# A change to a kernel

A Trainium2 kernel in raw Bass. Each change is traced through the code before it is run; then its result is given, and at the end why.

## The inputs

From the reference program:

~~~python
kernel_name = 'mk_macaron_d2_jaxref_r8_a78b52'
~~~

The reference program's inputs, by name, type and shape:

~~~text
L0_attn_x: float32 [16, 256, 128]
L0_attn_qkv_w: float32 [384, 128]
L0_attn_qkv_b: float32 [384]
L0_attn_out_w: float32 [128, 128]
L0_attn_out_b: float32 [128]
L0_ffn_wqkv: float32 [2, 128, 1536]
L0_ffn_q_scale: float32 [2, 64]
L0_ffn_k_scale: float32 [2, 64]
L0_ffn_wo: float32 [2, 512, 128]
L0_ffn_ln_g: float32 [2, 128]
L0_ffn_ln_b: float32 [2, 128]
L0_ffn_w1: float32 [2, 128, 682]
L0_ffn_b1: float32 [2, 682]
L0_ffn_w2: float32 [2, 341, 128]
L0_ffn_b2: float32 [2, 128]
L1_attn_qkv_weight: float32 [384, 128]
L1_attn_proj_weight: float32 [128, 128]
L1_attn_proj_bias: float32 [128]
L1_ffn_wr: float32 [128, 8]
L1_ffn_br: float32 [8]
L1_ffn_w1: float32 [8, 128, 512]
L1_ffn_b1: float32 [8, 512]
L1_ffn_w2: float32 [8, 512, 128]
L1_ffn_b2: float32 [8, 128]
~~~

## The kernel

This version passes the check below. Parts that the changes do not touch are left out, as marked.

~~~python
from contextlib import ExitStack
import numpy as np
import concourse.bass as bass
from concourse import mybir
F32 = mybir.dt.float32
F32R = mybir.dt.float32r
BF16 = mybir.dt.bfloat16
ALU = mybir.AluOpType
ACT = mybir.ActivationFunctionType
AX = mybir.AxisListType.X
SEQS, T, D = 16, 256, 128
LANES = 2
TURNS = SEQS // LANES
TILES = T // 128
P = 128
HEADS, DH, WIN = 8, 64, 64
INNER = HEADS * DH
HID = int(D * 4 * 2 / 3)
HC = 3
DEPTH = 2
QK_SCALE = 8.0
ST_HEADS = ((0, 2), (1, 3), (0, 2, 4, 6), (4, 6), (5, 7), (1, 3, 5, 7))
J0W, J1W = 192, 128
JW = J0W + J1W
AH, ADH = 16, 8
SLOT = 32
O_TILE = (AH - 1) * (ADH + 1) + P
ROW_POS, ROW_ONE, ROW_MHI, ROW_MLO = 24, 25, 26, 27
NE, EF = 8, 512
EC = EF // P
LH = 32
LDH = D // LH
EPS = 1e-5
MASKED = -1e30
LN_SET = "natural_log_exp_and_others"
LN_RATE = dict(x_in=1, mean_ready=1, centered=1, squared=1, var_ready=1, log_var=1, rstd=1, normed=1)
LAYER_RATE = dict(
    h_hi=2, h_lo=2, qk_ready=1, qk_sb=1, v_ready=1, v_sb=1, sq_sb=1, ss=1, ss_max=1, ln_ss=1, rnorm=1,
    t_cos=1, t_sin=1, t_sum=1, qk_rot=1, qkT_ready=1, qT_sb=1, kT_sb=1, q_bf=1, k_bf=1, s_ready=3, s_max=3,
    m_hi=1, m_lo=1, mT_ready=1, mT_sb=1, st_ready=6, p_sb=6, o_ready=1, o_rec=1, o_sb=1, oT_ready=1,
    oT_hi=1, oT_lo=1, proj_ready=1, resid=1, up_ready=1, gelu_sb=1, u_sb=1, u_hi=1, u_lo=1, down_ready=1,
    resid2=1)
def ffn_rates():
    r = {k: v * DEPTH for k, v in LAYER_RATE.items()}
    for k, v in LN_RATE.items():
        r[k] = v * (1 + DEPTH)
    r["x_in"] = 1
    r["x_out"] = 1
    return r
ATTN_RATE = LN_RATE | dict(
    h_hi=1, h_lo=1, qk_ready=1, t_cos=2, qT_sb=2, qk_rot=2, v_ready=1, v_sb=1, s_ready=4, s_max=4, m_hi=1, m_lo=1,
    mT_ready=1, mT_sb=1, st_ready=AH, p_sb=AH, o_ready=AH, o_rec=1, o_sb=1, oT_ready=1, oT_hi=1, oT_lo=1,
    proj_ready=1, x_out=1)
MOE_RATE = LN_RATE | dict(
    h_hi=1, h_lo=1, qk_ready=1, ss=1, ss_max=1, t_cos=1, t_sin=1, t_sum=1, qk_rot=1, qkT_ready=1, mT_sb=1,
    mT_ready=1, up_ready=NE, gelu_sb=NE, u_hi=NE, u_lo=NE, down_ready=NE, u_sb=NE + 1, oT_ready=1, x_out=1)
LIN_RATE = LN_RATE | dict(
    h_hi=1, h_lo=1, qk_ready=1, v_ready=1, qT_sb=1, v_sb=1, s_ready=1, m_hi=1, m_lo=1, o_ready=1,
    t_sum=1, o_rec=1, o_sb=1, oT_hi=1, oT_lo=1, proj_ready=1, x_out=1)
PHASES = [("ffn", ffn_rates()), ("attn", ATTN_RATE), ("ffn", ffn_rates()),
          ("moe", MOE_RATE), ("lin", LIN_RATE), ("moe", MOE_RATE)]
def shape_constants():
# ... lines 63 to 102 left out
    order = np.tile(np.arange(NE, 0, -1), (P, TILES))
# ... lines 104 to 112 left out
def build(nc, io, at):
    ctx = ExitStack()
    with ctx:
        def sb(name, shape, dt=F32, on=ctx):
            return on.enter_context(nc.sbuf_tensor(name, shape, dt))
        def sem(name):
            return ctx.enter_context(nc.semaphore(name))
        lanes = range(LANES)
        R = [ctx.enter_context(nc.psum_tensor(f"psum{L}", [P, 4, 512], F32)) for L in lanes]
        X = sb("x_all", [P, SEQS, T])
        Xl = [sb(f"x{L}", [P, T]) for L in lanes]
        Y = [sb(f"y{L}", [P, T + 1]) for L in lanes]
# ... lines 125 to 129 left out
        A = [w[:, 0:2048] for w in work]
        B = [w[:, 2048:4096] for w in work]
        C = [w[:, 4096:6144] for w in work]
# ... lines 133 to 136 left out
        PT = [w[:, 2048:2048 + HEADS * JW].rearrange("p (h i) -> p h i", h=HEADS) for w in work]
        q_par = [(w[:, 0:1024].rearrange("p (c t) -> p c t", c=4), w[:, 4608:5632].rearrange("p (c t) -> p c t", c=4))
                 for w in work]
        O = [w[:, 0:TILES * INNER] for w in work]
        U = [w[:, 2048:2048 + HC * T].rearrange("p (c t) -> p c t", c=HC) for w in work]
        G = [w[:, 2816:2816 + HC * T].rearrange("p (c t) -> p c t", c=HC) for w in work]
# ... lines 143 to 152 left out
        parity = sb("parity", [P, 2])
# ... lines 154 to 166 left out
        b1 = sb("b1", [P, DEPTH, 2 * HC])
# ... lines 168 to 172 left out
        AW = 4 * P * 2 + 2 * P
        LW = 4 * P
        FW = 3 * INNER + 4 * P + 2 * HC * P + HC * P
        aw_hi, aw_lo = sb("attn_w_hi", [P, AW], F32R), sb("attn_w_lo", [P, AW], F32R)
        N_STAGE = at["slope_eye"][1]
# ... lines 178 to 185 left out
        with ExitStack() as ffn_only:
# ... lines 187 to 190 left out
            V = [w[:, 0:TILES * HEADS * (DH + 1)].rearrange("p (t h d) -> p t h d", t=TILES, h=HEADS) for w in Vw]
# ... lines 192 to 203 left out
        S = {name: [sem(f"{name}{L}") for L in lanes] for name in sorted(set().union(*[r for _, r in PHASES]))}
# ... lines 205 to 209 left out
        def counter(ph, turn):
            base = {n: sum(r.get(n, 0) for _, r in PHASES[:ph]) * TURNS for n in S}
            base["x_out"] += 1
            rate = PHASES[ph][1]
            def value(name, k=1):
                return turn * rate[name] + (base[name] + k)
            return value
        def st_task(L, k):
            hs = ST_HEADS[k]
            lo, hi, w = (J0W, JW, J1W) if len(hs) == 4 else (0, J0W, J0W)
            return (PT[L][:, hs[0]:hs[-1] + 1:2, lo:hi],
                    R[L][:, k % 4, 0:len(hs) * w].rearrange("p (h i) -> p h i", h=len(hs)))
        def APT(L, t):
            return C[L][:, (t % 4) * 512:(t % 4 + 1) * 512]
        def AV(L):
            return Vw[L][:, 0:TILES * AH * (ADH + 1)]\
                .rearrange("p (t h d) -> p t h d", t=TILES, h=AH)
        def EG(L):
            return A[L][:, 0:EC * T].rearrange("p (c t) -> p c t", c=EC)
        def ffn_turns(engine, ph, outer, slot):
            def body(turn, follows):
                v = counter(ph, turn)
                nxt = lambda name, k=1: v(name, k + PHASES[ph][1][name])
                ahead = [(L, ph, nxt, turn + 1) if follows else None for L in lanes]
                slot((1, 0, v, turn), (0, 0, v, turn), None)
                slot((0, 1, v, turn), (1, 0, v, turn), None)
                slot((1, 1, v, turn), (0, 1, v, turn), ahead[0])
                slot((0, 0, nxt, turn + 1) if follows else None, (1, 1, v, turn), ahead[1])
# ... lines 238 to 246 left out
        N_C = 8 + 12
        N_SMALL = 26
# ... lines 249 to 280 left out
            def load(dst, src):
                nonlocal n
                n += 1
                eng.dma_start(dst, src, allow_slow_non_contiguous=True).then_inc(small_loaded, 16)
# ... lines 285 to 305 left out
        def const(name):
            return io["consts"][:, at[name][0]:at[name][1]]
        @block_.gpsimd
        def _(pool):
            for l in range(DEPTH):
                pool.memset(raw_rest[l], 0.0).then_inc(pads, 1)
            pool.memset(b1[:, :, :], 0.0).then_inc(pads, 1)
            pool.wait_ge(pads, 3)
            load_small(pool)
# ... lines 315 to 321 left out
            def ffn(ph):
                with pool.Fori(0, TURNS) as turn:
                    v = counter(ph, turn)
                    for l in range(DEPTH):
                        for L in lanes:
# ... lines 327 to 330 left out
                            for g in range(4):
                                for s in range(2):
                                    o_, i_ = slice(32 * s, 32 * s + 32), slice(32 - 32 * s, 64 - 32 * s)
                                    last = pool.tensor_tensor(
                                        b[:, g, :, o_], a[:, g, :, i_],
                                        t[:, g, o_].unsqueeze(1).to_broadcast([P, HEADS, 32]), ALU.mult)
                            last.then_inc(S["t_sin"][L], 1)
            ffn(0)
            ffn(2)
        @block_.scalar
        def _(act):
            def ln_stages(v, k, L, src_free=None):
                act.wait_ge(S["centered"][L], v("centered", k))
                act.activation(sqr[L][:, :], cen[L][:, :], ACT.Square).then_inc(S["squared"][L], 1)
            def ln_rstd(v, k, L, bank=3):
                act.wait_ge(S["var_ready"][L], v("var_ready", k))
                act.activation(lnv[L][:, :], R[L][:, bank, T:2 * T], ACT.Ln, bias=eps[:, 0:1])\
                    .then_inc(S["log_var"][L], 1)
                act.wait_ge(S["log_var"][L], v("log_var", k))
                act.activation(rst[L][:, :], lnv[L][:, :], ACT.Exp, scale=-0.5).then_inc(S["rstd"][L], 1)
            def layer_norm(v, k):
                for L in lanes:
                    ln_stages(v, k, L)
                for L in lanes:
                    ln_rstd(v, k, L)
            def ffn_slot(first, second, ahead):
                if second:
                    exps(second, range(3, 4))
                if first:
                    L, l, v, _ = first
                    act.wait_ge(S["qk_ready"][L], v("qk_ready", l + 1))
                    act.activation(A[L], R[L][:, :, :].rearrange("p b n -> p (b n)"), ACT.Copy)\
                        .then_inc(S["qk_sb"][L], 1)
                    act.wait_ge(S["qk_sb"][L], v("qk_sb", l + 1))
                    act.activation(sqs[:, :], A[L], ACT.Square).then_inc(S["sq_sb"][L], 1)
                if second:
                    exps(second, range(4, 6))
                if first:
                    act.wait_ge(S["v_ready"][L], v("v_ready", l + 1))
                    act.activation(V[L][:, :, :, 0:DH],
                                   R[L][:, 0:2, :].rearrange("p t (h d) -> p t h d", h=HEADS), ACT.Copy)\
                        .then_inc(S["v_sb"][L], 1)
                    act.wait_ge(S["ss_max"][L], v("ss_max", l + 1))
                    act.activation(sm[L][:, 64:96], sm[L][:, 32:64], ACT.Ln, scale=65536.0)\
                        .then_inc(S["ln_ss"][L], 1)
                    act.wait_ge(S["ln_ss"][L], v("ln_ss", l + 1))
                    act.activation(sm[L][:, 96:128], sm[L][:, 64:96], ACT.Exp, scale=-0.5,
                                   bias=half_ln[:, 0:1]).then_inc(S["rnorm"][L], 1)
                    act.wait_ge(S["qkT_ready"][L], v("qkT_ready", l + 1))
                    for g in range(2):
                        last = act.activation(q_par[L][g].rearrange("p c t -> p (c t)"),
                                              R[L][:, 2:4, :].rearrange("p b n -> p (b n)"), ACT.Copy,
                                              scale=parity[:, g:g + 1])
                    last.then_inc(S["qT_sb"][L], 1)
                if second:
                    M, m, w, _ = second
                    act.wait_ge(S["oT_ready"][M], w("oT_ready", m + 1))
                    act.activation(oh[M][:, :, :].rearrange("p c t -> p (c t)"),
                                   R[M][:, 0:2, :].rearrange("p b n -> p (b n)"), ACT.Copy)\
                        .then_inc(S["oT_hi"][M], 1)
                    ln_stages(w, 2 + m, M)
                    ln_rstd(w, 2 + m, M)
                if first:
                    exps(first, range(0, 2))
                if ahead:
                    outer_square(ahead)
                if second:
                    act.wait_ge(S["up_ready"][M], w("up_ready", m + 1))
                    for c in range(HC):
                        last = act.activation(G[M][:, c, :], R[M][:, 2 + c // 2, (c % 2) * T:(c % 2 + 1) * T],
                                              ACT.Gelu, bias=b1[:, m, HC + c:HC + c + 1])
                    last.then_inc(S["gelu_sb"][M], 1)
                    act.preload_act_table_set(LN_SET)
                if first:
                    exps(first, range(2, 3))
                if ahead:
                    outer_rstd(ahead)
            def outer_square(ahead):
                L, _, v, _ = ahead
                ln_stages(v, 1, L)
            def outer_rstd(ahead):
                L, _, v, _ = ahead
                ln_rstd(v, 1, L)
            def exps(second, banks):
                M, m, w, _ = second
                for k in banks:
                    act.wait_ge(S["st_ready"][M], w("st_ready", 6 * m + k + 1))
                    dst, src = st_task(M, k)
                    act.activation(dst, src, ACT.Exp).then_inc(S["p_sb"][M], 1)
            def ffn(ph):
                act.preload_act_table_set(LN_SET)
                ffn_turns(act, ph, (outer_square, outer_rstd), ffn_slot)
            def attn(ph):
                with act.Fori(0, TURNS) as turn:
                    v = counter(ph, turn)
                    layer_norm(v, 1)
                    for L in lanes:
                        for g, src in ((0, A), (1, B)):
                            act.wait_ge(S["t_cos"][L], v("t_cos", g + 1))
                            act.activation(ol[L][:, :, :].rearrange("p c t -> p (c t)") if g == 0 else
                                           oh[L][:, :, :].rearrange("p c t -> p (c t)"),
                                           src[L][:, 0:1024], ACT.Copy).then_inc(S["qT_sb"][L], 1)
                    for t in range(AH):
                        for L in lanes:
# ... lines 435 to 438 left out
                    for L in lanes:
                        act.wait_ge(S["oT_ready"][L], v("oT_ready", 1))
                        act.activation(hh[L][:, :], R[L][:, 0, 0:T], ACT.Copy).then_inc(S["oT_hi"][L], 1)
            def moe(ph):
                with act.Fori(0, TURNS) as turn:
# ... lines 444 to 446 left out
                    for e in range(NE):
                        for L in lanes:
                            act.wait_ge(S["up_ready"][L], v("up_ready", e + 1))
                            if e:
                                act.wait_ge(S["u_lo"][L], v("u_lo", e))
                            for c in range(EC):
                                last = act.activation(EG(L)[:, c, :], R[L][:, c // 2, (c % 2) * T:(c % 2 + 1) * T],
                                                      ACT.Gelu, bias=eb1[:, e, c:c + 1])
                            last.then_inc(S["gelu_sb"][L], 1)
            def lin(ph):
                with act.Fori(0, TURNS) as turn:
                    v = counter(ph, turn)
                    act.preload_act_table_set(LN_SET)
                    layer_norm(v, 1)
                    for L in lanes:
                        act.wait_ge(S["qk_ready"][L], v("qk_ready", 1))
                        act.activation(A[L][:, 0:T], R[L][:, 0, 0:T], ACT.Relu).then_inc(S["qT_sb"][L], 1)
                        act.wait_ge(S["v_ready"][L], v("v_ready", 1))
                        act.activation(A[L][:, T:3 * T], R[L][:, 1, :], ACT.Relu).then_inc(S["v_sb"][L], 1)
            def load(dst, src):
                act.dma_start(dst, src, allow_slow_non_contiguous=True).then_inc(c_loaded, 16)
# ... lines 468 to 490 left out
        def _(dve):
            steps = [0]
            def link(ins):
                steps[0] += 1
                ins.then_inc(chain, 1)
                dve.wait_ge(chain, steps[0])
            def split(hi, lo, src):
                link(dve.tensor_copy(hi, src))
                return dve.tensor_tensor(lo, src, hi.bitcast(F32), ALU.subtract)
# ... lines 500 to 537 left out
            def x_in(v, turn):
                for L in lanes:
                    dve.wait_ge(S["x_out"][L], v("x_out", 0))
                    dve.tensor_copy(Xl[L][:, :], X[:, turn * LANES + L, :]).then_inc(S["x_in"][L], 1)
            def center(v, k, L, src):
                dve.wait_ge(S["mean_ready"][L], v("mean_ready", k))
                dve.tensor_tensor(cen[L][:, :], src, R[L][:, 3, 0:T], ALU.subtract).then_inc(S["centered"][L], 1)
            def halves(L):
                return ((slice(0, 64), slice(0, T)), (slice(64, P), slice(1, T + 1)))
            def normed_split(v, k, kh, L):
                dve.wait_ge(S["rstd"][L], v("rstd", k))
                dve.tensor_tensor(cen[L][:, :], cen[L][:, :], rst[L][:, :], ALU.mult).then_inc(S["normed"][L], 1)
                dve.wait_ge(S["normed"][L], v("normed", k))
                dve.tensor_copy(hh[L][:, :], cen[L][:, :]).then_inc(S["h_hi"][L], 1)
                dve.wait_ge(S["h_hi"][L], v("h_hi", kh))
                dve.tensor_tensor(hl[L][:, :], cen[L][:, :], hh[L][:, :].bitcast(F32), ALU.subtract)\
                    .then_inc(S["h_lo"][L], 1)
            def ffn_slot(first, second, ahead):
                if first:
# ... lines 557 to 574 left out
                    dve.tensor_tensor(c_, a, t.unsqueeze(2).to_broadcast([P, 4, HEADS, DH]), ALU.mult)\
                        .then_inc(S["t_cos"][L], 1)
                    dve.wait_ge(S["sq_sb"][L], v("sq_sb", l + 1))
                    dve.tensor_reduce(sm[L][:, 0:32], sqs[:, :].rearrange("p (g d) -> p g d", d=DH), AX, ALU.add)\
                        .then_inc(S["ss"][L], 1)
                    dve.wait_ge(S["ss"][L], v("ss", l + 1))
                    dve.tensor_scalar(sm[L][:, 32:64], sm[L][:, 0:32], 1e-24, None, ALU.max)\
                        .then_inc(S["ss_max"][L], 1)
                    dve.wait_ge(S["t_sin"][L], v("t_sin", l + 1))
                    dve.wait_ge(S["t_cos"][L], v("t_cos", l + 1))
                    dve.tensor_tensor(C[L], C[L], B[L], ALU.add).then_inc(S["t_sum"][L], 1)
                    dve.wait_ge(S["rnorm"][L], v("rnorm", l + 1))
                    dve.wait_ge(S["t_sum"][L], v("t_sum", l + 1))
                    c_ = C[L].rearrange("p (g d) -> p g d", d=DH)
                    dve.tensor_tensor(c_, c_, sm[L][:, 96:128].unsqueeze(2).to_broadcast([P, 32, DH]), ALU.mult)\
                        .then_inc(S["qk_rot"][L], 1)
                if second:
                    M, m, w, turn = second
                    dve.wait_ge(S["o_ready"][M], w("o_ready", m + 1))
                    ov = R[M][:, :, :].rearrange("p b (h d) -> p b h d", h=4)
                    rec = sm[M][:, 144:160].rearrange("p (b h) -> p b h", b=4)
                    dve.reciprocal(rec, ov[:, :, :, DH]).then_inc(S["o_rec"][M], 1)
                    dve.wait_ge(S["o_rec"][M], w("o_rec", m + 1))
                    dve.tensor_tensor(O[M].rearrange("p (b h d) -> p b h d", b=4, h=4), ov[:, :, :, 0:DH],
                                      rec.unsqueeze(3).to_broadcast([P, 4, 4, DH]), ALU.mult)\
                        .then_inc(S["o_sb"][M], 1)
                if first:
                    dve.wait_ge(S["qkT_ready"][L], v("qkT_ready", l + 1))
                    dve.tensor_copy(qkT[L][:, 1].rearrange("p c t -> p (c t)"),
                                    R[L][:, 0:2, :].rearrange("p b n -> p (b n)")).then_inc(S["kT_sb"][L], 1)
                    dve.wait_ge(S["kT_sb"][L], v("kT_sb", l + 1))
                    dve.tensor_copy(qkb[L][:, 1], qkT[L][:, 1]).then_inc(S["k_bf"][L], 1)
                    dve.wait_ge(S["qT_sb"][L], v("qT_sb", l + 1))
                    dve.tensor_copy(qkb[L][:, 0], q_par[L][0])
                    dve.tensor_copy(qkb[L][:, 2], q_par[L][1]).then_inc(S["q_bf"][L], 1)
                if second:
                    dve.wait_ge(S["oT_hi"][M], w("oT_hi", m + 1))
                    dve.tensor_tensor(ol[M][:, :, :].rearrange("p c t -> p (c t)"),
                                      R[M][:, 0:2, :].rearrange("p b n -> p (b n)"),
                                      oh[M][:, :, :].rearrange("p c t -> p (c t)").bitcast(F32),
                                      ALU.subtract).then_inc(S["oT_lo"][M], 1)
                if first:
                    row_maxima(first, 0)
                if second:
                    dve.wait_ge(S["proj_ready"][M], w("proj_ready", m + 1))
                    for r, c in halves(M):
                        last = dve.tensor_tensor(Y[M][r, c], Y[M][r, c], R[M][r, 2, 0:T], ALU.add)
                    last.then_inc(S["resid"][M], 1)
                if first:
                    row_maxima(first, 1)
                if second:
                    dve.wait_ge(S["resid"][M], w("resid", m + 1))
                    center(w, 2 + m, M, Y[M][:, 0:T])
                if ahead:
                    outer_x(ahead)
                if first:
                    row_maxima(first, 2)
                    dve.wait_ge(S["s_max"][L], v("s_max", 3 * l + 3))
                    mx = sm[L][:, 128:144].rearrange("p (t h) -> p t h", t=TILES)
                    dve.tensor_copy(mneg[L][:, :, 0:HEADS], mx).then_inc(S["m_hi"][L], 1)
                    dve.wait_ge(S["m_hi"][L], v("m_hi", l + 1))
                    dve.tensor_tensor(mneg[L][:, :, HEADS:2 * HEADS], mx, mneg[L][:, :, 0:HEADS],
                                      ALU.subtract).then_inc(S["m_lo"][L], 1)
                if first:
                    dve.wait_ge(S["mT_ready"][L], v("mT_ready", l + 1))
                    dve.tensor_copy(mT[L][0:2 * HEADS, :], R[L][0:2 * HEADS, 2, 0:T]).then_inc(S["mT_sb"][L], 1)
                if second:
                    normed_split(w, 2 + m, 2 * m + 2, M)
                if ahead:
                    dve.wait_ge(S["h_lo"][M], w("h_lo", 2 * m + 2))
                    outer_center(ahead)
                if second:
                    dve.wait_ge(S["gelu_sb"][M], w("gelu_sb", m + 1))
                    for c in range(HC):
                        last = dve.scalar_tensor_tensor(
                            out=U[M][:, c, :], in0=R[M][:, c // 2, (c % 2) * T:(c % 2 + 1) * T],
                            scalar=b1[:, m, c:c + 1], in1=G[M][:, c, :], op0=ALU.add, op1=ALU.mult)
                    last.then_inc(S["u_sb"][M], 1)
                    dve.wait_ge(S["u_sb"][M], w("u_sb", m + 1))
                    dve.tensor_copy(oh[M][:, 0:HC, :], U[M][:, :, :]).then_inc(S["u_hi"][M], 1)
                    dve.wait_ge(S["u_hi"][M], w("u_hi", m + 1))
                    dve.tensor_tensor(ol[M][:, 0:HC, :], U[M][:, :, :], oh[M][:, 0:HC, :].bitcast(F32),
                                      ALU.subtract).then_inc(S["u_lo"][M], 1)
                    dve.wait_ge(S["down_ready"][M], w("down_ready", m + 1))
                    for r, c in halves(M):
                        last = dve.scalar_tensor_tensor(
                            out=Y[M][r, c], in0=R[M][r, 0, 0:T], scalar=b2[r, m:m + 1], in1=Y[M][r, c],
                            op0=ALU.add, op1=ALU.add)
                    last.then_inc(S["resid2"][M], 1)
                    if m == DEPTH - 1:
                        dve.wait_ge(S["resid2"][M], w("resid2", DEPTH))
                        for r, c in halves(M):
                            last = dve.scalar_tensor_tensor(
# ... lines 668 to 671 left out
            def row_maxima(first, g):
                L, l, v, _ = first
                dve.wait_ge(S["s_ready"][L], v("s_ready", 3 * l + g + 1))
                if g == 0:
                    dst, src = sm[L][:, 128:136], R[L][:, 0:2, :].rearrange("p b (h j) -> p b h j", h=4)
                    dst = dst.rearrange("p (h b) -> p b h", b=2)
                else:
                    b_ = 2 if g == 1 else 0
                    dst = sm[L][:, 132 + 4 * g:136 + 4 * g].rearrange("p (h b) -> p b h", b=2)
                    src = R[L][:, b_:b_ + 2, 0:2 * J0W].rearrange("p b (h j) -> p b h j", h=2)
                dve.tensor_reduce(dst, src, AX, ALU.max, negate=True).then_inc(S["s_max"][L], 1)
            def outer_x(ahead):
                L, ph, _, turn = ahead
                dve.wait_ge(S["x_out"][L], counter(ph, 0)("x_out", 0))
                dve.tensor_copy(Xl[L][:, :], X[:, turn * LANES + L, :]).then_inc(S["x_in"][L], 1)
            def outer_center(ahead):
                L, _, v, _ = ahead
                dve.wait_ge(S["x_in"][L], v("x_in"))
                dve.wait_ge(S["mean_ready"][L], v("mean_ready", 1))
                dve.tensor_tensor(cen[L][:, :], Xl[L][:, :], R[L][:, 1, T:2 * T], ALU.subtract)\
                    .then_inc(S["centered"][L], 1)
            def ffn(ph):
                ffn_turns(dve, ph, (outer_x, outer_center), ffn_slot)
            def ln_front(ph, v, turn):
                x_in(v, turn)
                for L in lanes:
                    dve.wait_ge(S["x_in"][L], v("x_in"))
                    center(v, 1, L, Xl[L][:, :])
                for L in lanes:
                    normed_split(v, 1, 1, L)
            def attn(ph):
                with dve.Fori(0, TURNS) as turn:
                    v = counter(ph, turn)
                    ln_front(ph, v, turn)
                    for L in lanes:
                        dve.wait_ge(S["qk_ready"][L], v("qk_ready"))
                        for g, (buf, tb, s) in enumerate(((A, Tq, float(ADH) ** -0.5), (B, Tk, 1.0))):
                            dve.scalar_tensor_tensor(
                                out=buf[L][:, 0:1024], in0=R[L][:, 2 * g:2 * g + 2, :].rearrange("p b n -> p (b n)"),
                                scalar=s, in1=tb[:, :, :].rearrange("p c t -> p (c t)"), op0=ALU.mult, op1=ALU.add)\
                                .then_inc(S["t_cos"][L], 1)
                    for L in lanes:
                        for g, (buf, hi, lo) in enumerate(((A, ol, lo_q), (B, oh, lo_k))):
                            dve.wait_ge(S["qT_sb"][L], v("qT_sb", g + 1))
                            hi_ = hi[L][:, :, :].rearrange("p c t -> p (c t)")
                            dve.scalar_tensor_tensor(
                                out=hi_, in0=hi_.bitcast(F32), scalar=lo[:, 0:1],
                                in1=buf[L][:, 0:1024], op0=ALU.mult, op1=ALU.add).then_inc(S["qk_rot"][L], 1)
                        dve.wait_ge(S["v_ready"][L], v("v_ready"))
                        dve.tensor_tensor(AV(L)[:, :, :, 0:ADH],
# ... lines 722 to 724 left out
                    for q in range(4):
                        for L in lanes:
                            dve.wait_ge(S["s_ready"][L], v("s_ready", q + 1))
                            dst = sm[L][:, 0:TILES * AH].rearrange("p (t h) -> p h t", t=TILES)[:, 4 * q:4 * q + 4, :]
                            dve.tensor_reduce(dst, R[L][:, :, :].rearrange("p b (t j) -> p b t j", t=TILES), AX,
                                              ALU.max, negate=True).then_inc(S["s_max"][L], 1)
                    for L in lanes:
                        dve.wait_ge(S["s_max"][L], v("s_max", 4))
                        mx = sm[L][:, 0:TILES * AH].rearrange("p (t h) -> p t h", t=TILES)
                        dve.tensor_copy(mpad[L][:, :, :, ROW_MHI], mx).then_inc(S["m_hi"][L], 1)
# ... lines 735 to 756 left out
                    for L in lanes:
                        dve.wait_ge(S["oT_hi"][L], v("oT_hi"))
                        dve.tensor_tensor(hl[L][:, :], R[L][:, 0, 0:T], hh[L][:, :].bitcast(F32), ALU.subtract)\
                            .then_inc(S["oT_lo"][L], 1)
                    for L in lanes:
                        dve.wait_ge(S["proj_ready"][L], v("proj_ready"))
                        dve.scalar_tensor_tensor(out=X[:, turn * LANES + L, :], in0=R[L][:, 1, 0:T], scalar=ab[:, 0:1],
                                                 in1=Xl[L][:, :], op0=ALU.add, op1=ALU.add).then_inc(S["x_out"][L], 1)
            def moe(ph):
                with dve.Fori(0, TURNS) as turn:
                    v = counter(ph, turn)
                    ln_front(ph, v, turn)
                    for L in lanes:
# ... lines 770 to 776 left out
                        dve.wait_ge(S["ss_max"][L], v("ss_max"))
                        dve.tensor_tensor(s3(32), s3(0), bc(16), ALU.is_ge).then_inc(S["t_cos"][L], 1)
                        dve.wait_ge(S["t_cos"][L], v("t_cos"))
                        dve.tensor_tensor(s3(48), s3(32), order[:, :, :], ALU.mult).then_inc(S["t_sin"][L], 1)
                        dve.wait_ge(S["t_sin"][L], v("t_sin"))
                        dve.tensor_reduce(sm[L][:, 18:20], s3(48), AX, ALU.max).then_inc(S["t_sum"][L], 1)
                        dve.wait_ge(S["t_sum"][L], v("t_sum"))
                        dve.tensor_tensor(s3(64), s3(48), bc(18), ALU.is_ge).then_inc(S["qk_rot"][L], 1)
                    for L in lanes:
                        dve.wait_ge(S["qkT_ready"][L], v("qkT_ready"))
                        dve.tensor_copy(B[L][0:NE, 0:T], R[L][0:NE, 3, T:2 * T]).then_inc(S["mT_sb"][L], 1)
                    for L in lanes:
                        dve.wait_ge(S["mT_ready"][L], v("mT_ready"))
                        dve.tensor_copy(B[L][:, T:2 * T], R[L][:, 3, 0:T]).then_inc(S["u_sb"][L], 1)
                    for e in range(NE):
                        for L in lanes:
                            dve.wait_ge(S["gelu_sb"][L], v("gelu_sb", e + 1))
                            if e:
                                dve.wait_ge(S["down_ready"][L], v("down_ready", e))
                            dve.tensor_copy(oh[L][:, :, :], EG(L)).then_inc(S["u_hi"][L], 1)
                            dve.wait_ge(S["u_hi"][L], v("u_hi", e + 1))
                            dve.tensor_tensor(ol[L][:, :, :], EG(L), oh[L][:, :, :].bitcast(F32), ALU.subtract)\
                                .then_inc(S["u_lo"][L], 1)
                        for L in lanes:
                            dve.wait_ge(S["down_ready"][L], v("down_ready", e + 1))
                            dve.wait_ge(S["u_sb"][L], v("u_sb", e + 1))
                            for t in range(TILES):
                                acc = B[L][:, T + t * P:T + (t + 1) * P]
                                last = dve.scalar_tensor_tensor(
                                    out=acc, in0=R[L][:, 2, t * P:(t + 1) * P],
                                    scalar=sm[L][:, 64 + t * NE + e:65 + t * NE + e], in1=acc,
                                    op0=ALU.mult, op1=ALU.add)
                            last.then_inc(S["u_sb"][L], 1)
                    for L in lanes:
                        dve.wait_ge(S["oT_ready"][L], v("oT_ready"))
# ... lines 812 to 814 left out
            def lin(ph):
                with dve.Fori(0, TURNS) as turn:
                    v = counter(ph, turn)
                    ln_front(ph, v, turn)
                    for L in lanes:
                        dve.wait_ge(S["s_ready"][L], v("s_ready"))
                        dve.tensor_tensor(B[L][:, 0:P], R[L][:, 2, 0:P], block[:, :], ALU.mult).then_inc(S["m_hi"][L], 1)
                        dve.tensor_scalar(B[L][:, P:2 * P], block[:, :], R[L][:, 2, P:P + 1], None, ALU.mult)\
                            .then_inc(S["m_lo"][L], 1)
                    for L in lanes:
                        dve.wait_ge(S["o_ready"][L], v("o_ready"))
                        dve.tensor_scalar(B[L][:, T:2 * T], R[L][:, 3, T:2 * T], 1e-15, None, ALU.add)\
                            .then_inc(S["t_sum"][L], 1)
                        dve.wait_ge(S["t_sum"][L], v("t_sum"))
                        dve.reciprocal(B[L][:, 2 * T:3 * T], B[L][:, T:2 * T]).then_inc(S["o_rec"][L], 1)
                        dve.wait_ge(S["o_rec"][L], v("o_rec"))
                        dve.tensor_tensor(B[L][:, 3 * T:4 * T], R[L][:, 3, 0:T], B[L][:, 2 * T:3 * T], ALU.mult)\
                            .then_inc(S["o_sb"][L], 1)
                        dve.wait_ge(S["o_sb"][L], v("o_sb"))
                        dve.tensor_copy(oh[L][:, 0, :], B[L][:, 3 * T:4 * T]).then_inc(S["oT_hi"][L], 1)
                        dve.wait_ge(S["oT_hi"][L], v("oT_hi"))
                        dve.tensor_tensor(ol[L][:, 0, :], B[L][:, 3 * T:4 * T], oh[L][:, 0, :].bitcast(F32),
                                          ALU.subtract).then_inc(S["oT_lo"][L], 1)
                    for L in lanes:
                        dve.wait_ge(S["proj_ready"][L], v("proj_ready"))
                        dve.scalar_tensor_tensor(out=X[:, turn * LANES + L, :], in0=R[L][:, 0, 0:T], scalar=lb_[:, 0:1],
                                                 in1=Xl[L][:, :], op0=ALU.add, op1=ALU.add).then_inc(S["x_out"][L], 1)
# ... lines 842 to 861 left out
        def _(pe):
            def three(out, w_hi, w_lo, x_hi, x_lo, first, last):
                pe.matmul(out, w_hi, x_hi, start=first, stop=False)
                pe.matmul(out, w_lo, x_hi, start=False, stop=False)
                return pe.matmul(out, w_hi, x_lo, start=False, stop=last)
            def mean(v, k, L, src):
                pe.matmul(R[L][:, 3, 0:T], ones[:, :], src, start=True, stop=True).then_inc(S["mean_ready"][L], 1)
            def var(v, k, L):
                pe.wait_ge(S["squared"][L], v("squared", k))
                pe.matmul(R[L][:, 3, T:2 * T], ones[:, :], sqr[L][:, :], start=True, stop=True)\
                    .then_inc(S["var_ready"][L], 1)
            def outer_norm(v):
                for L in lanes:
                    pe.wait_ge(S["x_in"][L], v("x_in"))
                    mean(v, 1, L, Xl[L][:, :])
                for L in lanes:
                    var(v, 1, L)
# ... lines 879 to 894 left out
            def ffn_slot(first, second, ahead):
# ... lines 896 to 922 left out
                        o = (h % 4) * P
                        out = lambda t: R[M][:, 2 * t + h // 4, o:o + P]
                        win = lambda t: Vw[M][:, (t * HEADS + h) * (DH + 1):(t * HEADS + h) * (DH + 1) + P]
                        pe.matmul(out(0), PT[M][:, h, 0:P], win(0), start=True, stop=True)
                        pe.matmul(out(1), PT[M][:, h, J0W:JW], win(1), start=True, stop=False,
                                  skip_group_check=True)
                        last = pe.matmul(out(1)[0:WIN, :], PT[M][:, h, P:J0W], win(0), start=False,
                                         stop=True, skip_group_check=True)
                    last.then_inc(S["o_ready"][M], 1)
                if first:
                    pe.wait_ge(S["qk_rot"][L], v("qk_rot", l + 1))
                    pe.wait_ge(S["v_sb"][L], v("v_sb", l + 1))
                    for g in range(2):
                        for c in range(4):
                            for t in range(TILES):
                                src = C[L].rearrange("p (t g n) -> p t g n", t=TILES, g=2)[:, t, g, c * P:(c + 1) * P]
                                o = (c % 2) * T + t * P
                                last = pe.transpose(R[L][:, 2 - 2 * g + c // 2, o:o + P], src, eye[:, :])
                    last.then_inc(S["qkT_ready"][L], 1)
                if second:
                    pe.wait_ge(S["o_sb"][M], w("o_sb", m + 1))
                    for c in range(4):
                        for t in range(TILES):
                            a = t * INNER + c * P
                            o = (c % 2) * T + t * P
                            last = pe.transpose(R[M][:, c // 2, o:o + P], O[M][:, a:a + P], eye[:, :])
                    last.then_inc(S["oT_ready"][M], 1)
                if first:
                    scores(first, 0)
                if second:
                    pe.wait_ge(S["oT_lo"][M], w("oT_lo", m + 1))
                    for c in range(4):
                        ws = slice(o1 + c * P, o1 + (c + 1) * P)
                        last = three(R[M][:, 2, 0:T], wh2[:, ws], wl2[:, ws], oh[M][:, c, :], ol[M][:, c, :],
                                     c == 0, c == 3)
                    last.then_inc(S["proj_ready"][M], 1)
                if first:
                    scores(first, 1)
                if second:
                    pe.wait_ge(S["resid"][M], w("resid", m + 1))
                    mean(w, 2 + m, M, Y[M][:, 0:T])
                if first:
# ... lines 965 to 977 left out
                if second:
                    pe.wait_ge(S["h_lo"][M], w("h_lo", 2 * m + 2))
                    for c in range(2 * HC):
# ... lines 981 to 984 left out
                        last = three(R[M][:, 2 * g + cc // 2, (cc % 2) * T:(cc % 2 + 1) * T], wh2[:, ws], wl2[:, ws],
                                     hh[M][:, :], hl[M][:, :], True, True)
                    last.then_inc(S["up_ready"][M], 1)
                if first:
                    transposed_scores(first, range(2, 3))
                if second:
                    pe.wait_ge(S["u_lo"][M], w("u_lo", m + 1))
                    if ahead:
                        outer_var(ahead)
                    for c in range(HC):
                        ws = slice(o3 + c * P, o3 + (c + 1) * P)
                        last = three(R[M][:, 0, 0:T], wh2[:, ws], wl2[:, ws], oh[M][:, c, :], ol[M][:, c, :],
                                     c == 0, c == HC - 1)
                    last.then_inc(S["down_ready"][M], 1)
            def scores(first, g):
                L, l, v, _ = first
                if g == 0:
                    pe.wait_ge(S["k_bf"][L], v("k_bf", l + 1))
                    pe.wait_ge(S["q_bf"][L], v("q_bf", l + 1))
                    w, per, hs, bank, m, tq, k0 = P, 4, range(8), 0, ms0, 0, 0
                else:
                    if g == 2:
                        pe.wait_ge(S["s_max"][L], v("s_max", 3 * l + 1))
                    w, per, tq, k0, m = J0W, 2, 1, WIN, ms1
                    bank, hs = (2, range(4)) if g == 1 else (0, range(4, 8))
                for i, h in enumerate(hs):
                    b_, o = bank + i % 2, (i // 2) * w
                    if i < 2:
                        pe.matmul(R[L][:, b_, 0:per * w], eyeb[:, :],
                                  m.unsqueeze(1).to_broadcast([P, per, w]),
                                  start=True, stop=False, skip_group_check=True)
                    last = pe.matmul(R[L][:, b_, o:o + w],
                                     qkb[L][:, 2 * (h % 2), h // 2, tq * P:(tq + 1) * P],
                                     qkb[L][:, 1, h // 2, k0:k0 + w], start=False,
                                     stop=True, skip_group_check=True)
                last.then_inc(S["s_ready"][L], 1)
            def transposed_scores(second, banks):
                M, m_, w_, _ = second
                if 0 in banks:
                    pe.wait_ge(S["mT_sb"][M], w_("mT_sb", m_ + 1))
# ... lines 1025 to 1042 left out
            def outer_mean(ahead):
                L, _, v, _ = ahead
                pe.wait_ge(S["x_in"][L], v("x_in"))
                pe.matmul(R[L][:, 1, T:2 * T], ones[:, :], Xl[L][:, :], start=True, stop=True)\
                    .then_inc(S["mean_ready"][L], 1)
            def outer_var(ahead):
                L, _, v, _ = ahead
                var(v, 1, L)
            def ffn(ph):
                ffn_turns(pe, ph, (outer_mean, outer_var), ffn_slot)
            def attn(ph):
                wq, wk, wv, wo = 0, 4 * P, 8 * P, 9 * P
                with pe.Fori(0, TURNS) as turn:
# ... lines 1056 to 1065 left out
                    for L in lanes:
                        pe.wait_ge(S["t_cos"][L], v("t_cos", 2))
                        for t in range(TILES):
                            ts_, ws = slice(t * P, (t + 1) * P), slice(wv, wv + P)
# ... lines 1070 to 1072 left out
                    for q in range(4):
                        for L in lanes:
                            if q == 0:
                                pe.wait_ge(S["v_sb"][L], v("v_sb"))
                            else:
                                pe.wait_ge(S["s_max"][L], v("s_max", q))
                            for s in range(4):
                                r = slice(SLOT * s, SLOT * s + SLOT)
# ... lines 1081 to 1083 left out
                            for s in range(4):
                                for t in range(TILES):
                                    a = t * T + t * P
                                    last = pe.matmul(R[L][:, s, a:a + P], slopeb[:, 4 * q + s, :],
                                                     relub[:, 1 - t, :], start=False, stop=True, skip_group_check=True)
                            last.then_inc(S["s_ready"][L], 1)
                    for L in lanes:
                        pe.wait_ge(S["m_lo"][L], v("m_lo"))
# ... lines 1092 to 1132 left out
                    for L in lanes:
                        pe.wait_ge(S["oT_lo"][L], v("oT_lo"))
                        ws = slice(wo, wo + P)
                        three(R[L][:, 1, 0:T], aw_hi[:, ws], aw_lo[:, ws], hh[L][:, :], hl[L][:, :], True, True)\
                            .then_inc(S["proj_ready"][L], 1)
            def moe(ph):
                with pe.Fori(0, TURNS) as turn:
# ... lines 1140 to 1147 left out
                    for L in lanes:
                        pe.wait_ge(S["qk_rot"][L], v("qk_rot"))
                        for t in range(TILES):
                            a = 64 + t * NE
                            last = pe.transpose(R[L][0:NE, 3, T + t * P:T + (t + 1) * P], sm[L][:, a:a + NE], eye[:, :])
                        last.then_inc(S["qkT_ready"][L], 1)
                    for L in lanes:
                        pe.wait_ge(S["mT_sb"][L], v("mT_sb"))
# ... lines 1156 to 1159 left out
                    for e in range(NE + 1):
                        for L in lanes:
                            if e < NE:
                                if e:
                                    pe.wait_ge(S["gelu_sb"][L], v("gelu_sb", e))
                                for c in range(EC):
                                    ws = slice(c * P, (c + 1) * P)
                                    last = three(R[L][:, c // 2, (c % 2) * T:(c % 2 + 1) * T], ew_hi[:, 0, e, ws],
                                                 ew_lo[:, 0, e, ws], hh[L][:, :], hl[L][:, :], True, True)
                                last.then_inc(S["up_ready"][L], 1)
                        for L in lanes:
                            if e:
                                pe.wait_ge(S["u_lo"][L], v("u_lo", e))
                                pe.wait_ge(S["u_sb"][L], v("u_sb", e))
                                for t in range(TILES):
                                    for c in range(EC):
                                        ws, ts_ = slice(c * P, (c + 1) * P), slice(t * P, (t + 1) * P)
                                        last = three(R[L][:, 2, ts_], oh[L][:, c, ts_], ol[L][:, c, ts_],
                                                     ew_hi[:, 1, e - 1, ws], ew_lo[:, 1, e - 1, ws], c == 0, c == EC - 1)
                                last.then_inc(S["down_ready"][L], 1)
                    for L in lanes:
                        pe.wait_ge(S["u_sb"][L], v("u_sb", NE + 1))
# ... lines 1182 to 1231 left out
def kernel(**inputs):
# ... lines 1233 to 1237 left out
    bias = f["L0_attn_qkv_b"].reshape(AH, 3, ADH)
# ... lines 1239 to 1256 left out
    io = {k: nc.dram_tensor(f"in_{k}", a.shape, F32, kind="ExternalInput").ap() for k, a in arrays.items()}
    io["out"] = nc.dram_tensor("out_0", (SEQS, T, D), F32, kind="ExternalOutput").ap()
# ... lines 1259 to 1262 left out
~~~

## The check

Each version is built for the chip and then run in the instruction-level simulator with its race detector on. The run must end, and the outputs must be finite and agree with the reference within bounds. A version can fail by a data race, a semaphore race, a deadlock, NaN or inf, wrong values, a read of memory that it has not written, or a refusal by the build. The simulator fills memory that was never written with NaN and refuses most reads of bytes that still belong to an earlier tile.

## Change 1, to the kernel above

~~~diff
--- before.py
+++ after.py
@@ -36,9 +36,9 @@
 LN_RATE = dict(x_in=1, mean_ready=1, centered=1, squared=1, var_ready=1, log_var=1, rstd=1, normed=1)
 LAYER_RATE = dict(
     h_hi=2, h_lo=2, qk_ready=1, qk_sb=1, v_ready=1, v_sb=1, sq_sb=1, ss=1, ss_max=1, ln_ss=1, rnorm=1,
-    t_cos=1, t_sin=1, t_sum=1, qk_rot=1, qkT_ready=1, qT_sb=1, kT_sb=1, q_bf=1, k_bf=1, s_ready=3, s_max=3,
+    t_cos=1, t_sin=1, t_sum=1, qk_rot=1, qkT_ready=2, qT_sb=1, kT_sb=1, q_bf=2, k_bf=1, s_ready=3, s_max=3,
     m_hi=1, m_lo=1, mT_ready=1, mT_sb=1, st_ready=6, p_sb=6, o_ready=1, o_rec=1, o_sb=1, oT_ready=1,
-    oT_hi=1, oT_lo=1, proj_ready=1, resid=1, up_ready=1, gelu_sb=1, u_sb=1, u_hi=1, u_lo=1, down_ready=1,
+    oT_hi=1, oT_lo=1, proj_ready=1, resid=1, up_ready=1, gelu_sb=HC, u_sb=1, u_hi=1, u_lo=1, down_ready=1,
     resid2=1)
 def ffn_rates():
     r = {k: v * DEPTH for k, v in LAYER_RATE.items()}
@@ -361,10 +361,13 @@
                     act.wait_ge(S["qk_ready"][L], v("qk_ready", l + 1))
                     act.activation(A[L], R[L][:, :, :].rearrange("p b n -> p (b n)"), ACT.Copy)\
                         .then_inc(S["qk_sb"][L], 1)
+                if second:
+                    exps(second, range(4, 5))
+                if first:
                     act.wait_ge(S["qk_sb"][L], v("qk_sb", l + 1))
                     act.activation(sqs[:, :], A[L], ACT.Square).then_inc(S["sq_sb"][L], 1)
                 if second:
-                    exps(second, range(4, 6))
+                    exps(second, range(5, 6))
                 if first:
                     act.wait_ge(S["v_ready"][L], v("v_ready", l + 1))
                     act.activation(V[L][:, :, :, 0:DH],
@@ -376,12 +379,15 @@
                     act.wait_ge(S["ln_ss"][L], v("ln_ss", l + 1))
                     act.activation(sm[L][:, 96:128], sm[L][:, 64:96], ACT.Exp, scale=-0.5,
                                    bias=half_ln[:, 0:1]).then_inc(S["rnorm"][L], 1)
-                    act.wait_ge(S["qkT_ready"][L], v("qkT_ready", l + 1))
+                    act.wait_ge(S["qkT_ready"][L], v("qkT_ready", 2 * l + 1))
                     for g in range(2):
                         last = act.activation(q_par[L][g].rearrange("p c t -> p (c t)"),
                                               R[L][:, 2:4, :].rearrange("p b n -> p (b n)"), ACT.Copy,
                                               scale=parity[:, g:g + 1])
                     last.then_inc(S["qT_sb"][L], 1)
+                    act.activation(qkb[L][:, 2].rearrange("p c t -> p (c t)"),
+                                   R[L][:, 2:4, :].rearrange("p b n -> p (b n)"), ACT.Copy,
+                                   scale=parity[:, 1:2]).then_inc(S["q_bf"][L], 1)
                 if second:
                     M, m, w, _ = second
                     act.wait_ge(S["oT_ready"][M], w("oT_ready", m + 1))
@@ -397,9 +403,8 @@
                 if second:
                     act.wait_ge(S["up_ready"][M], w("up_ready", m + 1))
                     for c in range(HC):
-                        last = act.activation(G[M][:, c, :], R[M][:, 2 + c // 2, (c % 2) * T:(c % 2 + 1) * T],
-                                              ACT.Gelu, bias=b1[:, m, HC + c:HC + c + 1])
-                    last.then_inc(S["gelu_sb"][M], 1)
+                        act.activation(G[M][:, c, :], R[M][:, 2 + c // 2, (c % 2) * T:(c % 2 + 1) * T],
+                                       ACT.Gelu, bias=b1[:, m, HC + c:HC + c + 1]).then_inc(S["gelu_sb"][M], 1)
                     act.preload_act_table_set(LN_SET)
                 if first:
                     exps(first, range(2, 3))
@@ -599,14 +604,13 @@
                                       rec.unsqueeze(3).to_broadcast([P, 4, 4, DH]), ALU.mult)\
                         .then_inc(S["o_sb"][M], 1)
                 if first:
-                    dve.wait_ge(S["qkT_ready"][L], v("qkT_ready", l + 1))
+                    dve.wait_ge(S["qkT_ready"][L], v("qkT_ready", 2 * l + 2))
                     dve.tensor_copy(qkT[L][:, 1].rearrange("p c t -> p (c t)"),
                                     R[L][:, 0:2, :].rearrange("p b n -> p (b n)")).then_inc(S["kT_sb"][L], 1)
                     dve.wait_ge(S["kT_sb"][L], v("kT_sb", l + 1))
                     dve.tensor_copy(qkb[L][:, 1], qkT[L][:, 1]).then_inc(S["k_bf"][L], 1)
                     dve.wait_ge(S["qT_sb"][L], v("qT_sb", l + 1))
-                    dve.tensor_copy(qkb[L][:, 0], q_par[L][0])
-                    dve.tensor_copy(qkb[L][:, 2], q_par[L][1]).then_inc(S["q_bf"][L], 1)
+                    dve.tensor_copy(qkb[L][:, 0], q_par[L][0]).then_inc(S["q_bf"][L], 1)
                 if second:
                     dve.wait_ge(S["oT_hi"][M], w("oT_hi", m + 1))
                     dve.tensor_tensor(ol[M][:, :, :].rearrange("p c t -> p (c t)"),
@@ -644,8 +648,8 @@
                     dve.wait_ge(S["h_lo"][M], w("h_lo", 2 * m + 2))
                     outer_center(ahead)
                 if second:
-                    dve.wait_ge(S["gelu_sb"][M], w("gelu_sb", m + 1))
                     for c in range(HC):
+                        dve.wait_ge(S["gelu_sb"][M], w("gelu_sb", HC * m + c + 1))
                         last = dve.scalar_tensor_tensor(
                             out=U[M][:, c, :], in0=R[M][:, c // 2, (c % 2) * T:(c % 2 + 1) * T],
                             scalar=b1[:, m, c:c + 1], in1=G[M][:, c, :], op0=ALU.add, op1=ALU.mult)
@@ -938,7 +942,7 @@
                                 src = C[L].rearrange("p (t g n) -> p t g n", t=TILES, g=2)[:, t, g, c * P:(c + 1) * P]
                                 o = (c % 2) * T + t * P
                                 last = pe.transpose(R[L][:, 2 - 2 * g + c // 2, o:o + P], src, eye[:, :])
-                    last.then_inc(S["qkT_ready"][L], 1)
+                        last.then_inc(S["qkT_ready"][L], 1)
                 if second:
                     pe.wait_ge(S["o_sb"][M], w("o_sb", m + 1))
                     for c in range(4):
@@ -1000,7 +1004,7 @@
                 L, l, v, _ = first
                 if g == 0:
                     pe.wait_ge(S["k_bf"][L], v("k_bf", l + 1))
-                    pe.wait_ge(S["q_bf"][L], v("q_bf", l + 1))
+                    pe.wait_ge(S["q_bf"][L], v("q_bf", 2 * l + 2))
                     w, per, hs, bank, m, tq, k0 = P, 4, range(8), 0, ms0, 0, 0
                 else:
                     if g == 2:
~~~

### Trace

1. The hunks, in order.
 - `LAYER_RATE`: `qkT_ready` 1 to 2, `q_bf` 1 to 2, `gelu_sb` 1 to HC=3.
 - ACT `ffn_slot`: the two late `exps` banks are split, with bank 4 now between the `qk_sb` increment and its wait.
 - ACT: the `qkT_ready` wait becomes `2 * l + 1`. A third activation writes `qkb[L][:, 2]` from `R[L]` banks 2:4 and increments `q_bf`.
 - ACT Gelu: one `gelu_sb` increment per c.
 - DVE: the `qkT_ready` wait becomes `2 * l + 2`, the copy into `qkb[L][:, 2]` goes, and the copy into `qkb[L][:, 0]` increments `q_bf`.
 - DVE: `gelu_sb` is waited on per c.
 - PE: the `qkT_ready` increment moves inside `for g`.
 - PE `scores`: the `q_bf` wait becomes `2 * l + 2`.

2. Rates and counts. `ffn_rates` multiplies by DEPTH=2, giving `qkT_ready` 4, `q_bf` 4 and `gelu_sb` 6 per turn. With zero base, turn 0: layer 0 waits 1 and 2 on `qkT_ready`, layer 1 waits 3 and 4. Turn 3 starts at 12 and waits 13 to 16; turn 7 starts at 28 and waits 29 to 32. `counter` forms `base` from the same rates, so later phases shift with it; `MOE_RATE` keeps `qkT_ready=1` and `gelu_sb=NE`, and its printed waits use the new base. For `gelu_sb`, `HC * m + c + 1` runs 1..3 for m=0 and 4..6 for m=1. `nxt` adds the full turn rate. The counts agree. Whether an omitted line also waits on one of the three semaphores cannot be seen.

3. `exps(second, range(4, 5))` moved earlier. It waits for `st_ready` at 6m+5 and reads `R[M]` bank 0, while the neighbouring ACT work uses lane L. Could moving it before the square block something? In the old order ACT squared first and only then waited for `st_ready` 5; now `sq_sb` comes after it. PE would have to need `sq_sb` of lane L before it issues the transposed scores of lane M for a cycle. `sq_sb` feeds `ss`, `ss_max`, `rnorm` and `qk_rot`, and in the printed PE code `qk_rot` is waited on only after the `o_ready` block of M. The exact place of banks 4 and 5 on PE lies in omitted lines, but `o_ready` has to follow all `PT` tasks, and it precedes the `qk_rot` wait. No cycle appears in the printed code.

4. `q_bf` now has two incrementers, ACT and DVE. Can the PE wait at `2 * l + 2` be met by a wrong pair? ACT's next increment for this lane needs the next layer's `qkT_ready`, which PE issues only after passing this wait. So only one ACT and one DVE increment exist up to the value, and the full count needs both. Closed by PE's order through `pe.wait_ge(S["q_bf"][L], v("q_bf", 2 * l + 2))`.

5. The new activation's operands: PSUM banks 2:4 in, 1024 elements, a [P,1] scale from `parity[:, 1:2]`, and an SBUF output of the same 4 by T block that DVE used to copy. ScalarE may read PSUM. The value is q times the second parity column, the same quantity as `q_par[L][1]`, to rounding. Earlier readers of `qkb[L][:, 2]` are PE `scores` matmuls. PE's `qkT_ready` increment comes after them, and the Trainium skill's TensorE page says that matmuls complete in program order, so the overwrite is ordered.

6. PSUM under the early ACT read. PE transposes write bank `2 - 2 * g + c // 2`: g=0 fills banks 2 and 3, g=1 fills banks 0 and 1. ACT, released after g=0, reads banks 2:4 while PE fills 0:2. These are different banks, so no collision. DVE reads banks 0:2 only at `2 * l + 2`. PE later writes bank 2 in `scores(first, 1)`, after the `q_bf` wait that includes ACT's last read. The PSUM side holds.

7. SBUF under the early ACT write. ACT's loop, released at `2 * l + 1`, writes `q_par[L][0]` and `q_par[L][1]`. Their bytes: `w[:, 0:1024]` and `w[:, 4608:5632]`. The first lies in `A`, which spans 0:2048. The second lies inside `C = [w[:, 4096:6144] for w in work]`, at C columns 512 to 1535. The question is whether PE still reads those columns when ACT is let go.

8. PE's source is `C[L].rearrange("p (t g n) -> p t g n", t=TILES, g=2)[:, t, g, c * P:(c + 1) * P]`, so the column is t*1024 + g*512 + c*128. For g=0: 0..511 and 1024..1535. For g=1: 512..1023 (t=0) and 1536..2047 (t=1). The g=1, t=0 transposes read C columns 512..1023, that is `w` columns 4608..5119. The second ACT activation writes 4608..5631. The overlap is 512 columns on all 128 partitions.

9. Is anything ordering that write after those reads? ACT's waits before it: `ln_ss` (from ACT itself), `ss_max`, `v_ready`, then `qkT_ready` at `2 * l + 1`. That value is reached after the eight g=0 transposes only, since the increment now stands inside `for g`. The g=1 transposes follow on PE, and their increment is awaited only by DVE. `ss_max` and `v_ready` precede the transposes. Before the change the single increment followed all sixteen transposes, so the aliasing was covered; now it is not.

10. Could time hide it? The first activation, g=0 into `A`, separates the release from the second write, so in one timing PE may finish first. That gives no ordering: the skill's overview describes the engines as parallel, synchronised only by semaphores. No semaphore joins the g=1 reads to the second write. The pair first occurs in the first slot that has a `first`, and in every layer and lane.

11. The remaining gelu split: `G[M][:, c, :]` is awaited for each c. Up outputs at `2 * g + cc // 2` put the U half in banks 0 and 1 and the Gelu half in 2 and 3. For c=0, DVE reads bank 0 while ACT reads bank 2 or 3; for c=1, bank 0 against 3. DVE at c=2 reads bank 1, after the last Gelu. Disjoint banks; this split is sound.

12. Weighing: counts, PSUM banks, the second `q_bf` incrementer and the Gelu split hold. The unordered write of `q_par[L][1]` over C columns still being transposed is a write-after-read race present on every schedule as a missing order. The forecast is that the race detector reports it first.

Verdict before the run: it fails with a data race (chance of passing: 4 in 100).

### Result

The version failed with a data race.

~~~text
RaceCondition: Single-core race (core 0)
WRITE(work0) without proper synchronization with prior op READ(work0) which is PE instruction #75, but this WRITE is only synchronized with PE instructions through #74.
Prior Instruction I-3963 :  PE Matmult out=[dt.float32@psum0_set:[[2048, 128], [1, 128]]] in=[dt.float32@eye_set:[[128, 128], [1, 128]], dt.float32@work0_set+4608:[[6144, 128], [1, 128]]] start_tensor_calc=True stop_tensor_calc=True is_transpose=True tile_size=(128, 128) tile_position=(0, 0) 
Current Instruction I-280 : ACT Activation out=[dt.float32@work0_set+4608:[[6144, 128], [1, 1024]]] in=[dt.float32@psum0_set+1024:[[2048, 128], [1, 1024]], 0, dt.float32@parity_set+1:[[2, 128], [1, 1]], 0] func=ActivationFunctionType.Copy  update:S[qT_sb0]++1
~~~

## Trying a fix

Steps 7 to 9 found it. I-280 is the g=1 activation writing `work0` 4608 to 5631. I-3963, PE #75, is the g=1, t=0, c=0 transpose reading 4608 to 4735. ACT's count `2 * l + 1` covers PE only through #74.

~~~diff
--- before.py
+++ after.py
@@ -380,6 +380,6 @@
                     act.activation(sm[L][:, 96:128], sm[L][:, 64:96], ACT.Exp, scale=-0.5,
                                    bias=half_ln[:, 0:1]).then_inc(S["rnorm"][L], 1)
-                    act.wait_ge(S["qkT_ready"][L], v("qkT_ready", 2 * l + 1))
                     for g in range(2):
+                        act.wait_ge(S["qkT_ready"][L], v("qkT_ready", 2 * l + g + 1))
                         last = act.activation(q_par[L][g].rearrange("p c t -> p (c t)"),
                                               R[L][:, 2:4, :].rearrange("p b n -> p (b n)"), ACT.Copy,
~~~

The first activation keeps its early release, and its `A` bytes are not transpose sources. The second now waits for all sixteen transposes, so its write over `C` is ordered, as is the following write of `qkb[L][:, 2]`. PE issues the g=1 transposes with no wait on ACT between the groups, so no cycle arises, and no count changes. What remains is a fault hidden behind this one, likely only in left-out waits or aliases. Chance of passing: 90 in 100.

The patched version passed the check.

The pass bears out the unordered write as the reported fault. The patched version was not run on a chip. The patch cures the fault. It also holds the `qkb[L][:, 2]` write for all sixteen transposes, giving up that part of the early release; by the printed lines, placing that activation before the second wait would keep it. "its `A` bytes are not transpose sources" is too broad: `O[L]` shares them and feeds the `oT_ready` transposes, not the `qkT_ready` ones.

## Why change 1 failed

The deciding rule is that one engine's write needs semaphore waits that order it after another engine's earlier read of the same bytes. The Trainium skill's overview states that engines run in parallel and synchronise only by semaphores. In the original kernel the single increment after the last transpose protected this aliasing. A chip can be harmed: q data may replace k data not yet transposed (not run).

The trace in hindsight. Steps 8 and 9 decided it: the column map gave the overlap, and the wait list showed no order over it.

Step 3's no-cycle finding rested partly on left-out PE lines, and step 2 left open further waits in omitted lines. The patched version keeps the `exps` split, the two `q_bf` incrementers and the per-c Gelu waits, so the simulator accepts them together. No second fault was named.

To carry over. When an increment is moved earlier so that a consumer can start after part of a producer's work, check every SBUF buffer the consumer writes, by column range and through its aliases, against what the producer has still to read or write, and every SBUF buffer it reads against what the producer has still to write; in PSUM check by bank and quadrant, whatever the columns, and reads against reads too.
